# A change to a kernel

A Trainium2 kernel in Tile for eight cores. Each change is traced through the code before it is run; then its result is given, and at the end why.

## The inputs

From the reference program:

~~~python
kernel_name = 'mk_adj_preln_d2_adj_64_eb52b3'
_drawn_inputs = setup_float32
def setup_float32(seed: int = 0):
    np.random.seed(seed)
    _w = jnp.asarray
    def _rec_inputs():
        import jax
        import jax.numpy as jnp
        _gk = jax.random.key(0)
        x = -0.006082 + 1.001 * jax.random.normal(jax.random.fold_in(_gk, 1), (128, 128, 64), jnp.float32)
        _a = jax.random.bernoulli(jax.random.fold_in(_gk, 2), 0.0625, (128, 128, 128))
        _a = jnp.logical_or(_a, jnp.swapaxes(_a, -1, -2))
        _a = jnp.logical_or(_a, jnp.eye(128, dtype=bool))
        _af = _a.astype(jnp.float32)
        _af = _af * jax.random.uniform(jax.random.fold_in(_gk, 3), (128, 128, 128), jnp.float32, 0.05, 4.42607)
        adj = _af
        return x, adj
    x, adj = _rec_inputs()
    def _L0_gnn_setup():
        import jax, jax.numpy as jnp
        import numpy as np
        key = jax.random.key(0)
        ks = jax.random.split(key, 6)
        B, N, F, H, O = (2, 512, 64, 192, 64)
        x = jax.random.normal(ks[0], (B, N, F), dtype=jnp.float32)
        adj = jax.random.normal(ks[1], (B, N, N), dtype=jnp.float32)
        W1 = jax.random.normal(ks[2], (2 * F, H), dtype=jnp.float32) * (1.0 / np.sqrt(2 * F))
        b1 = jax.random.normal(ks[3], (H,), dtype=jnp.float32) * 0.02
        W2 = jax.random.normal(ks[4], (H, O), dtype=jnp.float32) * (1.0 / np.sqrt(H))
        b2 = jax.random.normal(ks[5], (O,), dtype=jnp.float32) * 0.02
        return {'x': x, 'adj': adj, 'W1': W1, 'b1': b1, 'W2': W2, 'b2': b2}
    _L0_gnn_all = _L0_gnn_setup()
    _L0_gnn_in = {k: v for k, v in _L0_gnn_all.items() if k in ('W1', 'b1', 'W2', 'b2', )}
    del _L0_gnn_all
    def _L1_gnn_setup():
        import jax, jax.numpy as jnp
        import numpy as np
        B, N, F_IN, F_OUT = (32, 2048, 64, 64)
        key = jax.random.key(0)
        k1, k2, k3 = jax.random.split(key, 3)
        vertices = jax.random.normal(k1, (B, N, F_IN), dtype=jnp.float32)
        g_mat = jax.random.uniform(k2, (B, N, N), dtype=jnp.float32)
        W = jax.random.normal(k3, (F_OUT, F_IN), dtype=jnp.float32) * (1.0 / np.sqrt(F_IN))
        return {'vertices': vertices, 'g_mat': g_mat, 'W': W}
    _L1_gnn_all = _L1_gnn_setup()
    _L1_gnn_in = {k: v for k, v in _L1_gnn_all.items() if k in ('W', )}
    del _L1_gnn_all
    return {
        "x": x,
        "adj": adj,
        "L0_gnn_W1": _L0_gnn_in["W1"],
        "L0_gnn_b1": _L0_gnn_in["b1"],
        "L0_gnn_W2": _L0_gnn_in["W2"],
        "L0_gnn_b2": _L0_gnn_in["b2"],
        "L1_gnn_W": _L1_gnn_in["W"],
    }
def setup_float32(seed=0):
    import zlib
    import numpy as np
    out = dict(_drawn_inputs(seed))
    spreads = {}
    factors = {}
    for name, (base, spread) in spreads.items():
        noise = np.random.default_rng([zlib.crc32(name.encode()), seed]).standard_normal(out[name].shape)
        drawn = base * np.exp(spread * noise) if base else spread * noise
        out[name] = jnp.asarray(drawn.astype(out[name].dtype))
    for name, factor in factors.items():
        out[name] = (out[name] * factor).astype(out[name].dtype)
    return out
def setup_inputs():
    return {k: jnp.asarray(v).astype(jnp.bfloat16) for k, v in setup_float32(0).items()}
~~~

## The kernel

This version passes the check below.

~~~python
from contextlib import ExitStack
import concourse.bass as bass
from concourse import mybir
from concourse.masks import make_identity, make_upper_triangular
BF = mybir.dt.bfloat16
F32 = mybir.dt.float32
ALU = mybir.AluOpType
ACTF = mybir.ActivationFunctionType
ENG = mybir.EngineType
NG = 16
NP = 8
F = 64
H = 192
T0 = 19
EB = 128
NON = 512.0
GROUPS = [[0], [1, 2], [3, 4], [5, 6], [7]]
SLOTG = [[0], [1, 2], [3, 4], [5, 6, 7]]
POOLT = ()
LAG = 3
FBP = 3
XH = T0 // 2
CHUNKS = ["A0", "B0", "A1", "B1", "XA", "XB", "L"]
def input_shard_spec():
    s = ("core_a", "core_b", "hbm")
    return {"x": (s, None, None), "adj": (s, None, None)}
def kernel(tc, ins, outs):
    nc = tc.nc
    x, adj, out = ins["x"], ins["adj"], outs[0]
    w1, b1, w2, b2, wl1 = (ins[k] for k in ("L0_gnn_W1", "L0_gnn_b1", "L0_gnn_W2", "L0_gnn_b2", "L1_gnn_W"))
    mm = nc.tensor.matmul
    kw = dict(skip_group_check=True)
    act = nc.scalar.activation
    dve, pool = nc.vector, nc.gpsimd
    with ExitStack() as es:
        cst = es.enter_context(tc.sbuf_pool(name="cst", bufs=1))
        wk = es.enter_context(tc.sbuf_pool(name="wk", bufs=2))
        wk3 = es.enter_context(tc.sbuf_pool(name="wk3", bufs=3))
        ev = es.enter_context(tc.sbuf_pool(name="ev", bufs=4))
        pg = es.enter_context(tc.psum_pool(name="pg", bufs=2))
        pa = es.enter_context(tc.psum_pool(name="pa", bufs=2))
        pm = es.enter_context(tc.psum_pool(name="pm", bufs=2))
        A = cst.tile([128, NG, 128], BF, name="A")
        X = cst.tile([128, NG, F], BF, name="X")
        W1 = cst.tile([128, 2, H], BF, name="W1")
        W2t = cst.tile([128, F], BF, name="W2t")
        W2bd = cst.tile([128, 128], BF, name="W2bd")
        Wn = cst.tile([128, 128], BF, name="Wn")
        b2r = cst.tile([128, 2, F], BF, name="b2r")
        b2p = cst.tile([128, 2, F], BF, name="b2p")
        b1b = cst.tile([128, 448], BF, name="b1b")
        h2s = [cst.tile([128, 192], BF, name=f"h2_{k}") for k in range(2)]
        b1T = cst.tile([128, 256], BF, name="b1T")
        W2x = cst.tile([128, F], BF, name="W2x")
        RC = cst.tile([128, 448], BF, name="RC")
        RN = cst.tile([128, 448], BF, name="RN")
        LP = cst.tile([128, 512], BF, name="LP")
        b1r = cst.tile([128, H], BF, name="b1r")
        VC = cst.tile([128, 128], BF, name="VC")
        ident = cst.tile([128, 128], BF, name="ident")
        tri = cst.tile([128, 128], BF, name="tri")
        stri = cst.tile([128, 128], BF, name="stri")
        trb = cst.tile([128, 128], BF, name="trb")
        iot = cst.tile([128, EB], F32, name="iot")
        iob = cst.tile([128, EB], F32, name="iob")
        o128 = cst.tile([128, 128], BF, name="o128")
        zero = cst.tile([128, 1], F32, name="zero")
        warm = cst.tile([128, 1], F32, name="warm")
        mhalf = cst.tile([128, NG], F32, name="mhalf")
        m128 = cst.tile([128, 128], BF, name="m128")
        one = cst.tile([128, 1], BF, name="one")
        S1 = cst.tile([128, H], BF, name="S1")
        W1bT = cst.tile([128, 256], BF, name="W1bT")
        WTbd = cst.tile([128, 128], BF, name="WTbd")
        XR = cst.tile([128, NG, F], F32, name="XR")
        adjT = cst.tile([128, NG * 128], BF, name="adjT")
        RK = cst.tile([128, NG * 128], BF, name="RK")
        mk = cst.tile([128, NG * 128], BF, name="mk")
        mvx = cst.tile([128, NG, 2], F32, name="mvx")
        rsx = cst.tile([128, NG], F32, name="rsx")
        mks = cst.tile([128, NG * 128], BF, name="mks")
        ne = cst.tile([128, NG], F32, name="ne")
        offs = cst.tile([128, 2, NG], F32, name="offs")
        offb = cst.tile([128, NG], BF, name="offb")
        E8 = [cst.tile([128, 8, 2, F], BF, name=f"E8_{p}") for p in range(NP)]
        def adj_load(eng, a, b):
            eng.dma_start(out=A[:, a:b, :], in_=adj[a:b].rearrange("g j k -> j g k"))
        def x_load(eng, a, b):
            eng.dma_start(out=X[:, a:b, :], in_=x[a:b].rearrange("g j f -> j g f"))
        def gcols(g, n=1):
            return slice(g * 128, (g + n) * 128)
        def layernorm_stats(xin, n, tag):
            st = wk.tile([128, n, 6], F32, name=f"st{tag}")
            mv = wk.tile([128, n, 2], F32, name=f"mv{tag}")
            for g in range(n):
                dve.bn_stats(out=st[:, g, :], in_=xin[:, g, :])
            for g in range(n):
                dve.bn_aggr(out=mv[:, g, :], in_=st[:, g, :])
            rs = wk.tile([128, n], F32, name=f"rs{tag}")
            pool.tensor_scalar(rs[:], mv[:, :, 1], 1e-5, None, op0=ALU.add)
            pool.tensor_tensor(rs[:], rs[:], mhalf[:, 0:n], op=ALU.pow)
            return mv, rs
        def ranks(grp):
            g0, n = 2 * grp[0], 2 * len(grp)
            c = gcols(g0, n)
            yield "P"
            pt = pm.tile([128, n * 128], BF, name="pt", tag="mp")
            for g in range(n):
                nc.tensor.transpose(pt[:, gcols(g)], A[:, g0 + g, :], ident[:])
            yield "E"
            act(adjT[:, c], pt[:], ACTF.Copy)
            yield "E"
            dve.tensor_scalar(mk[:, c], adjT[:, c], 0.0, None, op0=ALU.is_gt)
            yield "P"
            pr = pm.tile([128, n * 128], F32, name="pr", tag="mp")
            mm(pr[:], lhsT=trb[:], rhs=mk[:, c], start=True, stop=True)
            yield "E"
            act(RK[:, c], pr[:], ACTF.Copy, bias=NON)
            yield "E"
            dve.tensor_scalar(mks[:, c], RK[:, c], float(T0), None, op0=ALU.is_lt)
        def degrees(g0, n):
            yield "P"
            pd = pm.tile([128, n], F32, name="pd", tag="mp")
            for g in range(n):
                mm(pd[:, g : g + 1], lhsT=mk[:, gcols(g0 + g)], rhs=one[:], start=(g == 0), stop=True, **kw)
            yield "E"
            dve.tensor_scalar(ne[:, g0 : g0 + n], pd[:], float(T0), float(-T0), op0=ALU.min, op1=ALU.add)
            ov = wk.tile([128, n], BF, name="ov")
            dve.tensor_scalar(ov[:], pd[:], float(-T0), 0.0, op0=ALU.add, op1=ALU.max)
            yield "P"
            pf = pm.tile([128, 2, n], F32, name="pf", tag="mp")
            mm(pf[:, 0, :], lhsT=stri[:], rhs=ov[:], start=True, stop=True, **kw)
            mm(pf[:, 1, :], lhsT=tri[:], rhs=ov[:], start=False, stop=True, **kw)
            yield "E"
            act(offs[:, :, g0 : g0 + n], pf[:], ACTF.Copy)
            pool.tensor_copy(offb[:, g0 : g0 + n], offs[:, 0, g0 : g0 + n])
        def overflow_edges(grp, lohi, lob, res, pfx="", RK=RK):
            g0, n = 2 * grp[0], 2 * len(grp)
            pl = cst if pfx else wk
            yield "P"
            pk = pm.tile([128, n * 128], BF, name="pk", tag="mp")
            for g in range(n):
                nc.tensor.transpose(pk[:, gcols(g)], RK[:, gcols(g0 + g)], ident[:])
            yield "E"
            rkN = pl.tile([128, n, 128], BF, name=pfx + "rkN")
            act(rkN[:].rearrange("p g k -> p (g k)"), pk[:], ACTF.Copy)
            jl = pl.tile([128, n, EB], BF, name=pfx + "jl")
            jh = pl.tile([128, n, EB], BF, name=pfx + "jh")
            J = pl.tile([128, n, EB], BF, name=pfx + "J")
            for g in range(n):
                for k, t in ((0, jl), (1, jh)):
                    pool.tensor_scalar(t[:, g, :], iot[:], lohi[:, k, g0 + g : g0 + g + 1], None, op0=ALU.is_ge)
                pool.tensor_tensor(J[:, g, :], jl[:, g, :], jh[:, g, :], op=ALU.subtract)
                yield "E"
            yield "E"
            yield "P"
            pj = pm.tile([128, n * 128], BF, name="pj", tag="mp")
            for g in range(n):
                nc.tensor.transpose(pj[:, gcols(g)], J[:, g, :], ident[:])
            yield "E"
            JT = pl.tile([128, n, 128], BF, name=pfx + "JT")
            act(JT[:].rearrange("p g j -> p (g j)"), pj[:], ACTF.Copy)
            yield "P"
            pq = pm.tile([128, n, EB], F32, name="pq", tag="mp")
            for g in range(n):
                mm(pq[:, g, :], lhsT=rkN[:, g, :], rhs=J[:, g, :], start=(g == 0), stop=False, **kw)
                mm(pq[:, g, :], lhsT=lob[:, g0 + g : g0 + g + 1].broadcast_to([128, 128]), rhs=J[:, g, :], start=False, stop=True, **kw)
            yield "E"
            K = pl.tile([128, n, EB], BF, name=pfx + "K")
            dve.tensor_tensor(K[:], pq[:], iob[:].unsqueeze(1).broadcast_to([128, n, EB]), op=ALU.is_equal)
            for i, p in enumerate(grp):
                res[p] = (J, JT, K, 2 * i)
        def moments(g0, n):
            yield "E"
            st = wk.tile([128, n, 6], F32, name="sta")
            for g in range(0, n, 4):
                if g:
                    yield "E"
                m = min(g + 4, n)
                for u in range(g, m):
                    dve.bn_stats(out=st[:, u, :], in_=X[:, g0 + u, :])
                for u in range(g, m):
                    dve.bn_aggr(out=mvx[:, g0 + u, :], in_=st[:, u, :])
            c = slice(g0, g0 + n)
            pool.tensor_scalar(rsx[:, c], mvx[:, c, 1], 1e-5, None, op0=ALU.add)
            pool.tensor_tensor(rsx[:, c], rsx[:, c], mhalf[:, 0:n], op=ALU.pow)
        def nodes(p, res, pfx="", X=X, mvx=mvx, rsx=rsx):
            pl = cst if pfx else wk3
            yield "E"
            u = slice(2 * p, 2 * p + 2)
            hn = pl.tile([128, 2, F], BF, name=pfx + "hn")
            if p > 0:
                xm = pl.tile([128, 2, F], F32, name="xma")
                pool.tensor_tensor(xm[:], X[:, u, :], mvx[:, u, 0:1].broadcast_to([128, 2, F]), op=ALU.subtract)
                pool.tensor_tensor(hn[:], xm[:], rsx[:, u].unsqueeze(2).broadcast_to([128, 2, F]), op=ALU.mult)
                yield "E"
            else:
                for g in range(2):
                    dve.tensor_scalar(hn[:, g, :], X[:, 2 * p + g, :], mvx[:, 2 * p + g, 0:1], rsx[:, 2 * p + g : 2 * p + g + 1], op0=ALU.subtract, op1=ALU.mult)
            yield "P"
            ph = pm.tile([128, 128], BF, name="ph", tag="mp")
            nc.tensor.transpose(ph[:], hn[:].rearrange("p g f -> p (g f)"), ident[:])
            def bias():
                pc = pm.tile([128, 448], F32, name="pc", tag="mp")
                mm(pc[:], lhsT=m128[:], rhs=b1b[:], start=True, stop=False)
                return pc
            pc = bias() if p == 0 and not pfx else None
            yield "E"
            hT = pl.tile([128, 128], BF, name=pfx + "hT")
            dve.tensor_scalar(hT[:], ph[:], 0.0, None, op0=ALU.max)
            yield "P"
            pc = pc or bias()
            mm(pc[:], lhsT=hT[:], rhs=RC[:], start=False, stop=True)
            yield "E"
            C = pl.tile([128, 448], BF, name=pfx + "C")
            act(C[:], pc[:], ACTF.Copy)
            d = res.setdefault(p, {})
            d["C"], d["hT"] = C, hT
            if not pfx:
                yield "P"
                pat = pm.tile([128, 512], F32, name="pat", tag="mp")
                for b in range(4):
                    mm(pat[:, gcols(b)], lhsT=LP[:, gcols(b)], rhs=hT[:], start=True, stop=True, **kw)
                yield "E"
                aT = pl.tile([128, 512], BF, name="aT")
                act(aT[:], pat[:], ACTF.Copy)
                d["aT"] = aT
            yield "P"
            pan = pm.tile([128, 448], F32, name="pan", tag="mp")
            mm(pan[:], lhsT=hT[:], rhs=RN[:], start=True, stop=True)
            yield "E"
            AN = pl.tile([128, 448], BF, name=pfx + "AN")
            act(AN[:], pan[:], ACTF.Copy)
            if not pfx:
                ra = pl.tile([128, 512], BF, name="ra")
                dve.tensor_scalar(ra[:], aT[:], 0.0, None, op0=ALU.max)
                d["ra"] = ra
            d["AN"] = AN
        def overflow_add(p, ovf, nd, acc, pfx=""):
            J, JT, K, o = ovf[p]
            C, AN = nd[p]["C"], nd[p]["AN"]
            pl = cst if pfx else wk
            yield "P"
            pe = pm.tile([128, 384], F32, name="pe", tag="mp")
            for g in range(2):
                mm(pe[:, gcols(g)], lhsT=C[:, gcols(g)], rhs=K[:, o + g, :], start=(g == 0), stop=False, **kw)
                mm(pe[:, gcols(g)], lhsT=AN[:, gcols(g)], rhs=J[:, o + g, :], start=False, stop=True, **kw)
            for M, oh in ((C, K), (AN, J)):
                for g in range(2):
                    mm(pe[:, 256:384], lhsT=M[:, 256 + 64 * g : 384 + 64 * g], rhs=oh[:, o + g, :], start=False, stop=(M is AN and g == 1), **kw)
            yield "E"
            RO = pl.tile([128, 384], BF, name=pfx + "RO")
            act(RO[:], pe[:], ACTF.Relu, scale=-1.0)
            yield "P"
            py = pm.tile([128, 256], F32, name="py", tag="mp")
            mm(py[:, 0:64], lhsT=RO[:, 0:128], rhs=W2t[:], start=True, stop=False, **kw)
            mm(py[:, 64:128], lhsT=RO[:, 128:256], rhs=W2t[:], start=False, stop=False, **kw)
            mm(py[:, 0:128], lhsT=RO[:, 256:384], rhs=W2bd[:], start=False, stop=True, **kw)
            mm(py[:, 0:128], lhsT=o128[:], rhs=b2r[:].rearrange("p a f -> p (a f)"), start=False, stop=True, **kw)
            mm(py[:, 128:256], lhsT=nd[p]["hT"][:], rhs=VC[:], start=False, stop=False, **kw)
            mm(py[:, 128:256], lhsT=o128[:], rhs=b2p[:].rearrange("p a f -> p (a f)"), start=False, stop=True, **kw)
            yield "E"
            YD = pl.tile([128, 256], BF, name=pfx + "YD")
            act(YD[:], py[:], ACTF.Copy)
            Y, D = YD[:, 0:128], YD[:, 128:256]
            yield "P"
            if pfx:
                fa = pm.tile([128, 128], F32, name="fa", tag="mp")
                for g in range(2):
                    mm(fa[:, g * F : (g + 1) * F], lhsT=JT[:, o + g, :], rhs=Y[:, g * F : (g + 1) * F], start=(g == 0), stop=True, **kw)
                yield "E"
                dve.tensor_tensor(acc[p], fa[:].rearrange("p (g f) -> p g f", g=2), acc[p], op=ALU.add)
                return
            a, ra = acc[p], nd[p]["ra"]
            for g in range(2):
                o1, o2 = slice(g * F, (g + 1) * F), slice(128 + g * F, 128 + (g + 1) * F)
                mm(a[:, o1], lhsT=JT[:, o + g, :], rhs=Y[:, o1], start=False, stop=False, **kw)
                mm(a[:, o1], lhsT=mks[:, gcols(2 * p + g)], rhs=D[:, o1], start=False, stop=False, **kw)
                mm(a[:, o2], lhsT=ra[:, gcols(2 * g)], rhs=W2t[:], start=False, stop=False, **kw)
                mm(a[:, o2], lhsT=ra[:, gcols(2 * g + 1)], rhs=W2bd[:, 0:64], start=False, stop=True, **kw)
        def run(gen):
            for _ in gen:
                pass
        mx = []
        def fallback_count():
            allo = cst.tile([128, 1], F32, name="allo")
            dve.tensor_reduce(allo[:], offs[:, 1, :], axis=mybir.AxisListType.X, op=ALU.max)
            mxi = cst.tile([128, 1], mybir.dt.int32, name="mxi")
            dve.tensor_copy(mxi[:], allo[:])
            mx.append(mxi)
        def fallback():
            m = nc.values_load(mx[0][127:128, 0:1], min_val=0, max_val=128 * 128)
            with tc.If(m > EB, preferred_fallthrough_block=False):
                lohi = cst.tile([128, 2, 2], F32, name="lohi")
                lob = cst.tile([128, 2], BF, name="lob")
                fX = cst.tile([128, 2, F], BF, name="fX")
                fmv = cst.tile([128, 2, 2], F32, name="fmv")
                frs = cst.tile([128, 2], F32, name="frs")
                fRK = cst.tile([128, 256], BF, name="fRK")
                fS = cst.tile([128, 2, F], F32, name="fS")
                RKg = RK[:].rearrange("p (g j) -> p g j", g=NG)
                with tc.For_i(0, NG, 2) as g:
                    two = bass.ds(g, 2)
                    dve.tensor_copy(lohi[:], offs[:, :, two])
                    dve.tensor_copy(fX[:], X[:, two, :])
                    dve.tensor_copy(fmv[:], mvx[:, two, :])
                    dve.tensor_copy(frs[:], rsx[:, two])
                    dve.tensor_copy(fRK[:].rearrange("p (g j) -> p g j", g=2), RKg[:, two, :])
                    dve.memset(fS[:], 0.0)
                    with tc.For_i(EB, m, EB):
                        dve.tensor_scalar(lohi[:], lohi[:], float(-EB), None, op0=ALU.add)
                        dve.tensor_copy(lob[:], lohi[:, 0, :])
                        fo, fn = {}, {}
                        run(overflow_edges([0], lohi, lob, fo, "f", fRK))
                        run(nodes(0, fn, "f", fX, fmv, frs))
                        run(overflow_add(0, fo, fn, {0: fS[:]}, "f"))
                    dve.tensor_tensor(XR[:, two, :], XR[:, two, :], fS[:], op=ALU.add)
        def base(p, acc):
            a = acc[p]
            yield "E"
            for g in range(2):
                xr = XR[:, 2 * p + g, :]
                dve.scalar_tensor_tensor(xr, a[:, 128 + g * F : 192 + g * F], ne[:, 2 * p + g : 2 * p + g + 1], xr, op0=ALU.mult, op1=ALU.add)
            yield "E"
            xr = XR[:, 2 * p : 2 * p + 2, :]
            dve.tensor_tensor(xr, a[:, 0:128].rearrange("p (g f) -> p g f", g=2), xr, op=ALU.add)
        def tail(p, cc):
            xr = XR[:, 2 * p : 2 * p + 2, :]
            yield "E"
            mv, rs = layernorm_stats(xr, 2, "b")
            xm = wk.tile([128, 2, F], F32, name="xm")
            h2 = h2s[p % 2]
            (dve if p == NP - 1 else pool).tensor_tensor(xm[:], xr, mv[:, :, 0:1].broadcast_to([128, 2, F]), op=ALU.subtract)
            yield "E"
            if p < NP - 1:
                yield "E"
                yield "E"
            dve.scalar_tensor_tensor(h2[:].rearrange("p (a f) -> p a f", f=F)[:, 0:3:2, :], xm[:], 0.0, rs[:].unsqueeze(2).broadcast_to([128, 2, F]), op0=ALU.max, op1=ALU.mult)
            yield "P"
            pg2 = pm.tile([128, 128], F32, name="pg2", tag="mp")
            for g in range(2):
                mm(pg2[:], lhsT=h2[:, 64 * g : 64 * g + 128], rhs=adjT[:, gcols(2 * p + g)], start=(g == 0), stop=(g == 1))
            yield "E"
            agT = wk.tile([128, 128], BF, name="agT")
            act(agT[:], pg2[:], ACTF.Copy)
            yield "P"
            po = pm.tile([128, 128], F32, name="po", tag="mp")
            mm(po[:], lhsT=agT[:], rhs=WTbd[:], start=True, stop=True, **kw)
            yield "E"
            y = cst.tile([128, 2, F], BF, name=f"y{p}")
            dve.tensor_tensor(y[:], po[:].rearrange("p (g f) -> p g f", g=2), xr, op=ALU.add)
            cc.remote_dma_broadcast_einops(E8[p][:], y[:], remote_sem=cc.sems[p], repeat="R p g f -> S p R g f")
        G = {}
        gdone = {}
        of_pair = {p: gi for gi, grp in enumerate(GROUPS) for p in grp}
        slotg = {p: gi for gi, grp in enumerate(SLOTG) for p in grp}
        def slot(gi, t):
            grp = SLOTG[gi]
            n = 256 * len(grp)
            if gi not in G:
                G[gi] = wk.tile([128, T0, n], BF, name="G")
            rk = RK[:, 256 * grp[0] : 256 * grp[0] + n]
            (pool if gi and t in POOLT else dve).tensor_scalar(G[gi][:, t, :], rk, float(t), None, op0=ALU.is_equal)
            gdone[gi] = t + 1
        def slots_upto(gi, t):
            for u in range(gdone.get(gi, 0), t):
                slot(gi, u)
        acc, nd, ovf = {}, {}, {}
        def gather(p, ch):
            gi = slotg[p]
            slots_upto(gi, {"0": 8, "1": 16, "A": 2 * XH, "B": 2 * XH, "L": T0}[ch[-1]])
            j0 = 256 * SLOTG[gi].index(p)
            C = nd[p]["C"]
            gp = pg.tile([128, 8, 128], F32, name="gp")
            px = None
            def gsl(g, u, m):
                return G[gi][:, u : u + m, j0 + g * 128 : j0 + (g + 1) * 128]
            def halves(dst, g, u, m):
                cx = C[:, 256 + 128 * g : 320 + 128 * g]
                for k in range(2):
                    mm(dst(k), lhsT=cx, rhs=gsl(g, u + k * XH, m), start=True, stop=True, **kw)
            if ch == "L":
                for g in range(2):
                    mm(gp[:, 4 * g : 4 * g + 3, :], lhsT=C[:, gcols(g)], rhs=gsl(g, 16, 3), start=True, stop=True, **kw)
                for g in range(2):
                    halves(lambda k: gp[64 * k : 64 * k + 64, 4 * g + 3, :], g, 8, 1)
                px = pm.tile([128, 128], F32, name="px", tag="mp")
                for g in range(2):
                    mm(px[64 * g : 64 * g + 64, :], lhsT=C[:, 256 + 128 * g : 320 + 128 * g], rhs=gsl(g, T0 - 1, 1), start=True, stop=True, **kw)
            elif ch[0] == "X":
                for u in (0, 4):
                    halves(lambda k: gp[64 * k : 64 * k + 64, u : u + 4, :], "AB".index(ch[1]), u, 4)
            else:
                g, t0 = "AB".index(ch[0]), 8 * int(ch[1])
                for u in (0, 4):
                    mm(gp[:, u : u + 4, :], lhsT=C[:, gcols(g)], rhs=gsl(g, t0 + u, 4), start=True, stop=True, **kw)
            return gp, px
        def evac(p, ch, gp):
            gp, px = gp
            Et = ev.tile([128, 8, 128], BF, name="E")
            act(Et[:], gp[:], ACTF.Copy)
            Em = None
            if px is not None:
                Em = wk.tile([128, 128], BF, name="Em")
                act(Em[:], px[:], ACTF.Copy)
            return Et, Em
        def slotmax(p, ch, Et):
            Et, Em = Et
            aT = nd[p]["aT"]
            R = ev.tile([128, 8, 128], BF, name="R")
            Rm = None
            if ch == "L":
                for g in range(2):
                    dve.tensor_tensor(R[:, 4 * g : 4 * g + 3, :], Et[:, 4 * g : 4 * g + 3, :], aT[:, gcols(2 * g)].unsqueeze(1).broadcast_to([128, 3, 128]), op=ALU.max)
                dve.tensor_tensor(R[:, 3:8:4, :], Et[:, 3:8:4, :], aT[:].rearrange("p (a j) -> p a j", a=4)[:, 1:4:2, :], op=ALU.max)
                Rm = wk.tile([128, 128], BF, name="Rm")
                for g in range(2):
                    h = slice(64 * g, 64 * g + 64)
                    dve.tensor_tensor(Rm[h, :], Em[h, :], aT[h, gcols(2 * g + 1)], op=ALU.max)
            else:
                b = {"A": 0, "B": 2}.get(ch[0], 1 if ch == "XA" else 3)
                dve.tensor_tensor(R[:], Et[:], aT[:, gcols(b)].unsqueeze(1).broadcast_to([128, 8, 128]), op=ALU.max)
            return R, Rm
        def slotsum(p, ch, R):
            R, Rm = R
            first = p not in acc
            if first:
                acc[p] = pa.tile([128, 512], F32, name="acc")
            a = acc[p]
            for u in range(8):
                if ch == "L":
                    g, w = u // 4, W2x if u % 4 == 3 else W2t
                elif ch[0] == "X":
                    g, w = "AB".index(ch[1]), W2x
                else:
                    g, w = "AB".index(ch[0]), W2t
                mm(a[:, g * F : (g + 1) * F], lhsT=R[:, u, :], rhs=w[:], start=first and u == 0, stop=False, **kw)
            if Rm is not None:
                mm(a[:, 0:128], lhsT=Rm[:], rhs=W2bd[:], start=False, stop=False, **kw)
        order = {ENG.PE, ENG.Activation, ENG.DVE, ENG.Pool}
        with tc.collective(replica_groups=[list(range(8))], shared_outs=[e[:] for e in E8], sems=8) as cc, tc.manual_schedule(engines=order):
            adj_load(nc.sync, 0, 2)
            for d in (0, 64):
                nc.scalar.dma_start(out=W1[d : d + 64, :, :], in_=w1[:, :].rearrange("(a f) h -> f a h", a=2))
            x_load(nc.sync, 0, 2)
            make_identity(nc, ident[:])
            make_upper_triangular(nc, tri[:])
            dve.memset(zero[:], 0.0)
            dve.memset(Wn[:], 0.0)
            for t in (RC, LP):
                dve.memset(t[:], 0.0)
            act(warm[:], zero[:], ACTF.Copy)
            nc.sync.dma_start(out=b1r[:], in_=b1[:].unsqueeze(0).broadcast_to([128, H]))
            nc.sync.dma_start(out=W2t[:], in_=w2[0:128, :])
            for d in (0, 64):
                nc.sync.dma_start(out=W2x[d : d + 64, :], in_=w2[128:192, :])
            adj_load(nc.sync, 2, 6)
            x_load(nc.sync, 2, 16)
            nc.sync.dma_start(out=b2r[:], in_=b2[:].unsqueeze(0).unsqueeze(0).broadcast_to([128, 2, F]))
            for d in (0, 64):
                nc.sync.dma_start(out=Wn[d : d + 64, d : d + 64], in_=wl1[:, :])
            adj_load(nc.sync, 6, 10)
            adj_load(nc.sync, 10, 16)
            dve.tensor_tensor(stri[:], tri[:], ident[:], op=ALU.subtract)
            dve.scalar_tensor_tensor(trb[:], ident[:], -NON, stri[:], op0=ALU.mult, op1=ALU.add)
            pool.memset(m128[:], -1.0 / 128.0)
            pool.memset(mhalf[:], -0.5)
            pool.memset(b1b[:, 320:384], 0.0)
            def upto(gen, k):
                for _ in range(k):
                    next(gen, None)
            rg, lg, ng = ranks(GROUPS[0]), moments(0, 2), nodes(0, nd)
            upto(rg, 2)
            run(lg)
            upto(rg, 2)
            dve.tensor_tensor(S1[:], W1[:, 0, :], W1[:, 1, :], op=ALU.add)
            for g in range(2):
                h = slice(64 * g, 64 * g + 64)
                act(RC[h, gcols(g)], W1[h, 1, 0:128], ACTF.Copy)
                act(RC[h, 256 + 128 * g : 320 + 128 * g], W1[h, 1, 128:H], ACTF.Copy)
                pool.tensor_copy(b1b[:, gcols(g)], b1r[:, 0:128])
                pool.tensor_copy(b1b[:, 256 + 128 * g : 320 + 128 * g], b1r[:, 128:H])
            upto(rg, 1)
            upto(ng, 2)
            run(rg)
            for g in range(2):
                h = slice(64 * g, 64 * g + 64)
                dve.tensor_copy(LP[h, gcols(2 * g)], S1[h, 0:128])
                dve.tensor_copy(LP[h, gcols(2 * g + 1)].rearrange("p (a f) -> p a f", a=2), S1[h, 128:H].unsqueeze(1).broadcast_to([64, 2, 64]))
            pool.memset(RN[:], 0.0)
            pool.memset(o128[:], 1.0 / 128.0)
            pool.memset(one[:], 1.0)
            for g in range(2):
                h = slice(64 * g, 64 * g + 64)
                pool.tensor_scalar(RN[h, gcols(g)], S1[h, 0:128], -1.0, None, op0=ALU.mult)
                pool.tensor_scalar(RN[h, 256 + 128 * g : 320 + 128 * g], S1[h, 128:H], -1.0, None, op0=ALU.mult)
            pool.iota(iot[:], pattern=[[1, EB]], base=0, channel_multiplier=0, allow_small_or_imprecise_dtypes=True)
            pool.iota(iob[:], pattern=[[1, EB]], base=T0, channel_multiplier=0, allow_small_or_imprecise_dtypes=True)
            pool.memset(W2bd[:], 0.0)
            for d in (0, 64):
                pool.tensor_copy(W2bd[d : d + 64, d : d + 64], W2x[d : d + 64, :])
            for t in h2s:
                pool.memset(t[:], 0.0)
            pool.dma_start(out=XR[:], in_=x.rearrange("g j f -> j g f"))
            upto(ng, 3)
            slots_upto(0, 4)
            upto(ng, 2)
            upto(ng, 1)
            slots_upto(0, 8)
            def weights():
                yield "P"
                pw = pm.tile([128, 640], BF, name="pw", tag="mp")
                nc.tensor.transpose(pw[:, 384:512], b1r[:, 0:128], ident[:])
                nc.tensor.transpose(pw[0:64, 512:640], b1r[:, 128:H], ident[:])
                nc.tensor.transpose(pw[:, 0:128], W1[:, 1, 0:128], ident[:])
                nc.tensor.transpose(pw[0:64, 128:256], W1[:, 1, 128:H], ident[:])
                nc.tensor.transpose(pw[:, 256:384], Wn[:], ident[:])
                yield "E"
                act(W1bT[:, 0:128], pw[:, 0:128], ACTF.Copy)
                act(W1bT[0:64, 128:256], pw[0:64, 128:256], ACTF.Copy)
                act(WTbd[:], pw[:, 256:384], ACTF.Copy)
                dve.tensor_copy(b1T[:, 0:128], pw[:, 384:512])
                dve.tensor_copy(b1T[0:64, 128:256], pw[0:64, 512:640])
                dve.memset(VC[:], 0.0)
                yield "P"
                pv = pm.tile([128, 2, F], F32, name="pv", tag="mp")
                for k, wT in enumerate((W1bT, b1T)):
                    mm(pv[:, k, :], lhsT=wT[:, 0:128], rhs=W2t[:], start=(k == 0), stop=False, **kw)
                    mm(pv[:, k, :], lhsT=wT[0:64, 128:256], rhs=W2bd[0:64, 0:64], start=False, stop=True, **kw)
                yield "E"
                for d in (0, 64):
                    act(VC[d : d + 64, d : d + 64], pv[d : d + 64, 0, :], ACTF.Copy, scale=-1.0)
                dve.tensor_tensor(b2p[:], pv[:, 1:2, :].broadcast_to([128, 2, F]), b2r[:], op=ALU.add)
            side = []
            done = set()
            def both(a, b):
                yield from a
                yield from b
            def add(key, gen, *needs):
                side.append([key, gen, None, needs])
            def ready(st):
                if not all(k in done for k in st[3]):
                    return None
                if st[2] is None:
                    st[2] = next(st[1])
                return st[2]
            def advance(st):
                st[2] = next(st[1], None)
                if st[2] is None:
                    side.remove(st)
                    done.add(st[0])
            def force(*keys):
                for st in list(side):
                    if st[0] in keys and st in side:
                        force(*st[3])
                        ready(st)
                        while st in side:
                            advance(st)
            def phase(ph, limit):
                k = 0
                for st in list(side):
                    if k == limit:
                        break
                    if ready(st) == ph:
                        advance(st)
                        k += 1
            add("w", weights())
            side.append(["n0", ng, "P", ("w",)])
            add("ln", moments(2, NG - 2))
            add("r1", ranks(GROUPS[1]))
            add("d0", degrees(0, 2))
            add("n1", nodes(1, nd), "ln")
            add("e0", overflow_edges(GROUPS[0], offs, offb, ovf), "d0")
            for k in range(2, len(GROUPS)):
                add(f"r{k}", ranks(GROUPS[k]))
            add("d1", degrees(2, NG - 2), *[f"r{k}" for k in range(1, len(GROUPS))])
            flow = [(p, ch) for p in range(NP) for ch in CHUNKS]
            N = len(flow)
            nchk = len(CHUNKS)
            gp, Et, R = {}, {}, {}
            for i in range(N + LAG):
                p, c = divmod(i, nchk)
                if i < N:
                    gi = of_pair[p]
                    if c == 0:
                        if p:
                            force(f"n{p}", *[f"r{of_pair[q]}" for q in SLOTG[slotg[p]]])
                        if p == FBP:
                            fallback()
                            done.add("fb")
                        add(f"o{p}", overflow_add(p, ovf, nd, acc), f"e{gi}", f"n{p}", f"s{p}")
                        if p == 0:
                            add("e1", overflow_edges(GROUPS[1], offs, offb, ovf), "d1")
                        elif p + 1 < NP:
                            add(f"n{p + 1}", nodes(p + 1, nd), "ln")
                            if gi + 1 < len(GROUPS) and GROUPS[gi][0] == p:
                                add(f"e{gi + 1}", overflow_edges(GROUPS[gi + 1], offs, offb, ovf), "d1")
                    if p == FBP - 1 and c == 2:
                        force("d1")
                        fallback_count()
                    gp[i] = gather(*flow[i])
                phase("P", 2)
                if i >= LAG:
                    q, d = divmod(i - LAG, nchk)
                    if d == 0 and q >= 2:
                        force(f"b{q - 2}")
                    slotsum(*flow[i - LAG], R.pop(i - LAG))
                    if d == 0:
                        done.add(f"s{q}")
                    if d == nchk - 1:
                        side.insert(0, [f"b{q}", base(q, acc), None, (f"o{q}", "d1")])
                        side.insert(1, [f"t{q}", tail(q, cc), None, (f"b{q}", f"t{q - 1}" if q else "fb")])
                if i < N:
                    Et[i] = evac(*flow[i], gp.pop(i))
                if 1 <= i <= N:
                    R[i - 1] = slotmax(*flow[i - 1], Et.pop(i - 1))
                phase("E", 99)
                if i < N:
                    si = slotg[p]
                    grp = SLOTG[si]
                    if gdone[si] < T0:
                        slots_upto(si, min(T0, gdone[si] + 2))
                    elif si + 1 < len(SLOTG) and all(f"r{of_pair[q]}" in done for q in SLOTG[si + 1]):
                        k = (p - grp[0]) * nchk + c + 1
                        slots_upto(si + 1, -(-T0 * k // (nchk * len(grp))))
            while side:
                phase("P", 2)
                phase("E", 99)
            ov = out.rearrange("(r g) j f -> j r g f", r=8)
            for p in range(NP):
                cc.wait_inc(cc.sems[p], 16, acquire=[E8[p][:]])
                for g in range(2):
                    nc.sync.dma_start(out=ov[:, :, 2 * p + g, :], in_=E8[p][:, :, g, :])
~~~

## The check

Each version is built for the chip and then run in the instruction-level simulator with its race detector on. The run must end, and the outputs must be finite and agree with the reference within bounds. A version can fail by a data race, a semaphore race, a deadlock, NaN or inf, wrong values, a read of memory that it has not written, or a refusal by the build. The simulator fills memory that was never written with NaN and refuses most reads of bytes that still belong to an earlier tile. Tile gives a tile its slot at its first write; tiles of one tag take their slots in the order in which the code first writes them, while other ready work may be reordered; a deadlock over slots is found when the kernel is built.

## Change 1, to the kernel above

~~~diff
--- before.py
+++ after.py
@@ -46,8 +46,7 @@
         W2t = cst.tile([128, F], BF, name="W2t")
         W2bd = cst.tile([128, 128], BF, name="W2bd")
         Wn = cst.tile([128, 128], BF, name="Wn")
-        b2r = cst.tile([128, 2, F], BF, name="b2r")
-        b2p = cst.tile([128, 2, F], BF, name="b2p")
+        b22 = cst.tile([128, 256], BF, name="b22")
         b1b = cst.tile([128, 448], BF, name="b1b")
         h2s = [cst.tile([128, 192], BF, name=f"h2_{k}") for k in range(2)]
         b1T = cst.tile([128, 256], BF, name="b1T")
@@ -173,10 +172,10 @@
         def moments(g0, n):
             yield "E"
             st = wk.tile([128, n, 6], F32, name="sta")
-            for g in range(0, n, 4):
+            for g in range(0, n, 2):
                 if g:
                     yield "E"
-                m = min(g + 4, n)
+                m = min(g + 2, n)
                 for u in range(g, m):
                     dve.bn_stats(out=st[:, u, :], in_=X[:, g0 + u, :])
                 for u in range(g, m):
@@ -204,16 +203,24 @@
                 pc = pm.tile([128, 448], F32, name="pc", tag="mp")
                 mm(pc[:], lhsT=m128[:], rhs=b1b[:], start=True, stop=False)
                 return pc
+            late = p >= 3
             pc = bias() if p == 0 and not pfx else None
             yield "E"
             hT = pl.tile([128, 128], BF, name=pfx + "hT")
             dve.tensor_scalar(hT[:], ph[:], 0.0, None, op0=ALU.max)
             yield "P"
-            pc = pc or bias()
-            mm(pc[:], lhsT=hT[:], rhs=RC[:], start=False, stop=True)
+            if late:
+                pc = pm.tile([128, 448], F32, name="pc", tag="mp")
+                mm(pc[:], lhsT=hT[:], rhs=RC[:], start=True, stop=True)
+            else:
+                pc = pc or bias()
+                mm(pc[:], lhsT=hT[:], rhs=RC[:], start=False, stop=True)
             yield "E"
             C = pl.tile([128, 448], BF, name=pfx + "C")
-            act(C[:], pc[:], ACTF.Copy)
+            if late:
+                dve.tensor_tensor(C[:], pc[:], b1b[:], op=ALU.subtract)
+            else:
+                act(C[:], pc[:], ACTF.Copy)
             d = res.setdefault(p, {})
             d["C"], d["hT"] = C, hT
             if not pfx:
@@ -256,12 +263,16 @@
             mm(py[:, 0:64], lhsT=RO[:, 0:128], rhs=W2t[:], start=True, stop=False, **kw)
             mm(py[:, 64:128], lhsT=RO[:, 128:256], rhs=W2t[:], start=False, stop=False, **kw)
             mm(py[:, 0:128], lhsT=RO[:, 256:384], rhs=W2bd[:], start=False, stop=True, **kw)
-            mm(py[:, 0:128], lhsT=o128[:], rhs=b2r[:].rearrange("p a f -> p (a f)"), start=False, stop=True, **kw)
-            mm(py[:, 128:256], lhsT=nd[p]["hT"][:], rhs=VC[:], start=False, stop=False, **kw)
-            mm(py[:, 128:256], lhsT=o128[:], rhs=b2p[:].rearrange("p a f -> p (a f)"), start=False, stop=True, **kw)
+            late = p >= 3
+            mm(py[:, 128:256], lhsT=nd[p]["hT"][:], rhs=VC[:], start=False, stop=late, **kw)
+            if not late:
+                mm(py[:], lhsT=o128[:], rhs=b22[:], start=False, stop=True, **kw)
             yield "E"
             YD = pl.tile([128, 256], BF, name=pfx + "YD")
-            act(YD[:], py[:], ACTF.Copy)
+            if late:
+                dve.tensor_tensor(YD[:], py[:], b22[:], op=ALU.add)
+            else:
+                act(YD[:], py[:], ACTF.Copy)
             Y, D = YD[:, 0:128], YD[:, 128:256]
             yield "P"
             if pfx:
@@ -399,28 +410,26 @@
             gp, px = gp
             Et = ev.tile([128, 8, 128], BF, name="E")
             act(Et[:], gp[:], ACTF.Copy)
-            Em = None
-            if px is not None:
-                Em = wk.tile([128, 128], BF, name="Em")
-                act(Em[:], px[:], ACTF.Copy)
-            return Et, Em
+            return Et, px
         def slotmax(p, ch, Et):
-            Et, Em = Et
+            Et, Rm = Et
             aT = nd[p]["aT"]
             R = ev.tile([128, 8, 128], BF, name="R")
-            Rm = None
             if ch == "L":
                 for g in range(2):
                     dve.tensor_tensor(R[:, 4 * g : 4 * g + 3, :], Et[:, 4 * g : 4 * g + 3, :], aT[:, gcols(2 * g)].unsqueeze(1).broadcast_to([128, 3, 128]), op=ALU.max)
                 dve.tensor_tensor(R[:, 3:8:4, :], Et[:, 3:8:4, :], aT[:].rearrange("p (a j) -> p a j", a=4)[:, 1:4:2, :], op=ALU.max)
-                Rm = wk.tile([128, 128], BF, name="Rm")
-                for g in range(2):
-                    h = slice(64 * g, 64 * g + 64)
-                    dve.tensor_tensor(Rm[h, :], Em[h, :], aT[h, gcols(2 * g + 1)], op=ALU.max)
             else:
                 b = {"A": 0, "B": 2}.get(ch[0], 1 if ch == "XA" else 3)
                 dve.tensor_tensor(R[:], Et[:], aT[:, gcols(b)].unsqueeze(1).broadcast_to([128, 8, 128]), op=ALU.max)
             return R, Rm
+        def lastmax(p, px):
+            aT = nd[p]["aT"]
+            Rm = wk.tile([128, 128], BF, name="Rm")
+            for g in range(2):
+                h = slice(64 * g, 64 * g + 64)
+                dve.tensor_tensor(Rm[h, :], px[h, :], aT[h, gcols(2 * g + 1)], op=ALU.max)
+            return Rm
         def slotsum(p, ch, R):
             R, Rm = R
             first = p not in acc
@@ -456,7 +465,7 @@
                 nc.sync.dma_start(out=W2x[d : d + 64, :], in_=w2[128:192, :])
             adj_load(nc.sync, 2, 6)
             x_load(nc.sync, 2, 16)
-            nc.sync.dma_start(out=b2r[:], in_=b2[:].unsqueeze(0).unsqueeze(0).broadcast_to([128, 2, F]))
+            nc.sync.dma_start(out=b22[:, 0:128].rearrange("p (a f) -> p a f", a=2), in_=b2[:].unsqueeze(0).unsqueeze(0).broadcast_to([128, 2, F]))
             for d in (0, 64):
                 nc.sync.dma_start(out=Wn[d : d + 64, d : d + 64], in_=wl1[:, :])
             adj_load(nc.sync, 6, 10)
@@ -530,7 +539,7 @@
                 yield "E"
                 for d in (0, 64):
                     act(VC[d : d + 64, d : d + 64], pv[d : d + 64, 0, :], ACTF.Copy, scale=-1.0)
-                dve.tensor_tensor(b2p[:], pv[:, 1:2, :].broadcast_to([128, 2, F]), b2r[:], op=ALU.add)
+                dve.tensor_tensor(b22[:, 128:256].rearrange("p (a f) -> p a f", a=2), pv[:, 1:2, :].broadcast_to([128, 2, F]), b22[:, 0:128].rearrange("p (a f) -> p a f", a=2), op=ALU.add)
             side = []
             done = set()
             def both(a, b):
@@ -566,13 +575,14 @@
                         k += 1
             add("w", weights())
             side.append(["n0", ng, "P", ("w",)])
-            add("ln", moments(2, NG - 2))
+            add("l1", moments(2, 2))
             add("r1", ranks(GROUPS[1]))
             add("d0", degrees(0, 2))
-            add("n1", nodes(1, nd), "ln")
+            add("n1", nodes(1, nd), "l1")
             add("e0", overflow_edges(GROUPS[0], offs, offb, ovf), "d0")
             for k in range(2, len(GROUPS)):
                 add(f"r{k}", ranks(GROUPS[k]))
+            add("ln", moments(4, NG - 4), "n1")
             add("d1", degrees(2, NG - 2), *[f"r{k}" for k in range(1, len(GROUPS))])
             flow = [(p, ch) for p in range(NP) for ch in CHUNKS]
             N = len(flow)
@@ -593,7 +603,7 @@
                             add("e1", overflow_edges(GROUPS[1], offs, offb, ovf), "d1")
                         elif p + 1 < NP:
                             add(f"n{p + 1}", nodes(p + 1, nd), "ln")
-                            if gi + 1 < len(GROUPS) and GROUPS[gi][0] == p:
+                            if gi + 1 < len(GROUPS) and GROUPS[gi][-1] == p:
                                 add(f"e{gi + 1}", overflow_edges(GROUPS[gi + 1], offs, offb, ovf), "d1")
                     if p == FBP - 1 and c == 2:
                         force("d1")
@@ -609,17 +619,19 @@
                         done.add(f"s{q}")
                     if d == nchk - 1:
                         side.insert(0, [f"b{q}", base(q, acc), None, (f"o{q}", "d1")])
-                        side.insert(1, [f"t{q}", tail(q, cc), None, (f"b{q}", f"t{q - 1}" if q else "fb")])
+                        side.insert(1, [f"t{q}", tail(q, cc), None, (f"b{q}", f"t{q - 1}" if 0 < q <= FBP else "fb")])
                 if i < N:
                     Et[i] = evac(*flow[i], gp.pop(i))
                 if 1 <= i <= N:
                     R[i - 1] = slotmax(*flow[i - 1], Et.pop(i - 1))
+                if i < N and Et[i][1] is not None:
+                    Et[i] = Et[i][0], lastmax(p, Et[i][1])
                 phase("E", 99)
                 if i < N:
                     si = slotg[p]
                     grp = SLOTG[si]
                     if gdone[si] < T0:
-                        slots_upto(si, min(T0, gdone[si] + 2))
+                        slots_upto(si, min(T0, gdone[si] + 4))
                     elif si + 1 < len(SLOTG) and all(f"r{of_pair[q]}" in done for q in SLOTG[si + 1]):
                         k = (p - grp[0]) * nchk + c + 1
                         slots_upto(si + 1, -(-T0 * k // (nchk * len(grp))))
~~~

### Trace

1. Hunks in diff order.
   - `b2r`/`b2p` (two [128,2,64] BF) become `b22` [128,256] BF.
   - `moments` steps by 2 groups instead of 4.
   - `nodes`: for p>=3, `pc` has no bias matmul and DVE subtracts `b1b`.
   - `overflow_add`: one bias matmul over all of `py`, or for p>=3 a DVE add of `b22`.
   - `evac`/`slotmax`: `Em` is gone; new `lastmax` reads `px` (PSUM, tag "mp") on DVE into `Rm`.
   - The b2 DMA and the `weights` add write the halves of `b22`.
   - `side`: "l1"=moments(2,2), and "ln"=moments(4,12) after "n1".
   - `e{gi+1}` is added at the last pair of a group.
   - `t{q}` for q>=4 needs "fb" instead of `t{q-1}`.
   - `lastmax` runs before `phase("E")`.
   - The slot rate goes from 2 to 4.

2. Who fills `b22`? The sync DMA writes 0:128 with b2 on all partitions. `weights` writes 128:256 as `pv[:, 1:2, :]` plus `b22[:, 0:128]`. The add has one PSUM input and one SBUF input, and its output is disjoint from its input. Its readers sit in `overflow_add`; "w" stands first in `side`, and o0 needs n0, which needs "w". o1 and o2 need e1, which needs d1, forced only at i=16, long after "w". Every byte is written in program order before its read, and Tile orders the engines.

3. Is the full-width bias matmul right under the has_written rule? `py` is 1 KiB of one bank. `py[:, 0:64]` with start=True clears the bank's bits; columns 64:128 then overwrite, and `W2bd` adds over 0:128. `py[:, 128:256]` with `VC` finds clear bits and overwrites. By then every column's bit is set, so `mm(py[:], lhsT=o128[:], rhs=b22[:], start=False` adds, as the Trainium skill states for set bits. The weight 1/128 over 128 equal rows gives b2 and b2p. For p>=3, DVE adds `b22` directly; its rows are equal on all partitions because the columns of `b1T` all hold b1. Values match.

4. Late `nodes`: `m128` is -1/128, so the early form gives hT·RC - b1. The late form subtracts `b1b`, whose columns 0:320 and 384:448 are copied and 320:384 zeroed before the flow. `start=True` now sits on the hT matmul, so no stale sum joins. The DVE operands are [128,448] fp32 PSUM and BF SBUF, with BF SBUF output. The fallback calls p=0, which is not late, and there `pc or bias()` still runs.

5. `moments`: (2,2) fills groups 2 and 3, exactly n1's `u = slice(2,4)`. (4,12) fills 4..15 in six steps, the last g=10, m=12. n2 and later need "ln"; at i=14 `force("n2")` forces "ln", whose need n1 was forced at i=7. The fallback at i=21 reads all of `mvx`, complete by then. There is no cycle: l1, n1, ln, n2.

6. Can `px` held for DVE block the two "mp" slots? At c=6, PE writes gp, then px, and then `phase("P", 2)` may write two more tiles; the second may have to wait for px's slot. px is released by `lastmax`. Before it on DVE stand the slots of this gather and `slotmax(i-1)`, which reads Et[i-1], evacuated by ACT in the previous iteration. R[i-1] reuses R[i-5], whose `slotsum` was emitted in iteration i-2. None of these waits on this iteration's PE work after px. In that iteration d = (i-3) mod 7 = 3, so no `force(b…)` intervenes. PE waits, DVE proceeds, PE resumes: no cycle.

7. `lastmax` operands: for g=1, px, aT and Rm all start at partition 64, with one PSUM and one SBUF input. All of px's rows 0:64 and 64:128 are written by the two matmuls. `aT` of pair p is emitted before `slotmax(p, "A0")`. `Et[i]` becomes (Et, Rm) before `slotmax` takes it at i+1; for i=55 that is i=56=N, inside `1 <= i <= N`. `Rm` has two slots and one use per 7 iterations, read three iterations later. The value skips one BF rounding, which is harmless.

8. Edges: e1 is added at p=0, e2 at p=2, e3 at p=4, e4 at p=6 (7<8 holds). o3 is ready once s3 is done at i=24, and e2 runs from about i=16. o7 has s7 at i=52, with e4 from 42. J, JT and K have two wk slots, so e3 takes e1's slot, read by o1 and o2. Could e3 write J before o2 is emitted? By `force("b1")` at i=24 at the latest e1 and o1 are complete; o2 has three P stages and stands ahead in the list, taking at the latest about i=25 to 27, while e3 first runs at 28. e2 and e4 reuse slots of e0 and e2 whose readers o0 and o4 come well earlier. Every addition is later than before, which widens the margin.

9. Tails no longer chain from q=4. Does `h2s[p % 2]` get overwritten in program order? A tail with `p < NP - 1` started at s writes h2 at s+3, reads it on PE at s+4 and sends at s+5. t0 starts at 21 (fb), t1 at 27, t2 at 33, t3 at 39, since a newer tail stands before an older one in the list. b4 is inserted at i=37 and ends at 38 at the earliest, so t4 starts at 38 and writes h2s[0] at 41. t2 wrote it at 36 and read it at 37. t3 writes h2s[1] at 42 and reads at 43; t5 starts no earlier than 45 and writes at 48. t6 and t7 come seven iterations after each. Distinct halves overlap, and the same half does not.

10. With t3 and t4 overlapping, xm, mv, rs and agT each have two slots, and t2's last reads of them are emitted by 38. P demand at 43 is t4's po and t3's pg2, within the limit of 2. The sends go out as 4 before 3, but each pair has its own `cc.sems[p]`, `E8[p]` and `y{p}`, and all cores run the same order. "fb" still precedes every tail: directly for 0 and 4..7, through the chain for 1..3.

11. Slot rate: for si=0, gdone goes 8, 12, 16, 19, capped by `min`. After that, SLOTG[1] is built only once r1 is in `done`, so RK is present. The second G slot is free then, and G[2] reuses G[0] only after p=0's gathers.

12. Weighing: the `b22` sums, the late biases, the moments split and the edges all close. The riskiest new access is t4's write to `h2s[0]` without the chain. It is closed by `side.insert(1, ...)` at i=37 together with t2's earlier read at 37. Next is px held for DVE, closed by `lastmax` standing behind only `slotmax(i-1)`. The forecast is that the check is met.

Verdict before the run: it passes the check (chance of passing: 88 in 100).

### Result

The version passed the check.

## Why change 1 passed

A near version deadlocked:

~~~text
concourse.bass_interp.DeadlockException: Deadlock detected!
Tile pk_1059 (needed by I-1019, BassTileConditionalBlock from kernel.py::304) is waiting for a slot of tag 'mp' of pool 'pm' (bufs=2); only 1 of that tag's slots is held (by px_971), but this control-flow block can't start until as many are free as its body uses.
If the tiles on a line above must be live at the same time, raise bufs= for their tag or give some of them another tag.
Core 0, ins I-1126, InstMatmult from kernel.py::407 deadlocked waiting for instruction I-1019, BassTileConditionalBlock from kernel.py::304 to start in instruction I-1126
[cut]
~~~

From that version to this one:

~~~diff
--- before.py
+++ after.py
@@ -413,20 +413,22 @@
             return Et, px
         def slotmax(p, ch, Et):
-            Et, Em = Et
+            Et, Rm = Et
             aT = nd[p]["aT"]
             R = ev.tile([128, 8, 128], BF, name="R")
-            Rm = None
             if ch == "L":
                 for g in range(2):
                     dve.tensor_tensor(R[:, 4 * g : 4 * g + 3, :], Et[:, 4 * g : 4 * g + 3, :], aT[:, gcols(2 * g)].unsqueeze(1).broadcast_to([128, 3, 128]), op=ALU.max)
                 dve.tensor_tensor(R[:, 3:8:4, :], Et[:, 3:8:4, :], aT[:].rearrange("p (a j) -> p a j", a=4)[:, 1:4:2, :], op=ALU.max)
-                Rm = wk.tile([128, 128], BF, name="Rm")
-                for g in range(2):
-                    h = slice(64 * g, 64 * g + 64)
-                    dve.tensor_tensor(Rm[h, :], Em[h, :], aT[h, gcols(2 * g + 1)], op=ALU.max)
             else:
                 b = {"A": 0, "B": 2}.get(ch[0], 1 if ch == "XA" else 3)
                 dve.tensor_tensor(R[:], Et[:], aT[:, gcols(b)].unsqueeze(1).broadcast_to([128, 8, 128]), op=ALU.max)
             return R, Rm
+        def lastmax(p, px):
+            aT = nd[p]["aT"]
+            Rm = wk.tile([128, 128], BF, name="Rm")
+            for g in range(2):
+                h = slice(64 * g, 64 * g + 64)
+                dve.tensor_tensor(Rm[h, :], px[h, :], aT[h, gcols(2 * g + 1)], op=ALU.max)
+            return Rm
         def slotsum(p, ch, R):
             R, Rm = R
@@ -623,4 +625,6 @@
                 if 1 <= i <= N:
                     R[i - 1] = slotmax(*flow[i - 1], Et.pop(i - 1))
+                if i < N and Et[i][1] is not None:
+                    Et[i] = Et[i][0], lastmax(p, Et[i][1])
                 phase("E", 99)
                 if i < N:
~~~

The easiest place to break is pair 2's `px` at i=20, where `ch == "L"`. At i=21 (p=3=`FBP`, c=0), `fallback()` emits `tc.If(m > EB, ...)` before `gather` and before `slotmax` of chunk 20. The rule comes from the near version's message: a control-flow block cannot start until as many slots of tag 'mp' are free as its body uses. Its body uses that tag through `overflow_edges`, `nodes` and `overflow_add`.

In the near version `evac` returned `px` as `Et, px`, and its only reader stood in `slotmax`: `dve.tensor_tensor(Rm[h, :], Em[h, :], ...)`. For chunk 20 that runs at i=21, behind the block. So `px_971` (this tile: the `px` of pairs 0 and 1 are read before the block, and those of later pairs are written after it) held one of 2 slots, the block waited for that slot, and the release stood after the block. I-1126, a matmul that likely belongs to the i=21 gather, is reported waiting for I-1019.

This version reads `px` in `lastmax(p, Et[i][1])`, called in the iteration that wrote it, after `slotmax` of the previous chunk and before `phase("E", 99)`. At i=20 that lies ahead of the block, so the slot is released. The original kernel was protected by `act(Em[:], px[:], ACTF.Copy)` in `evac`, also in the same iteration.

On a chip. No chip run of this version is shown, and a pass in the simulator leaves that open.

The trace in hindsight. Step 6 asked the right question, whether `px` can starve tag 'mp', and rightly named `lastmax` as the release. It tested only PE against DVE inside the L iteration. Steps 4 and 5 mention the fallback, but no step weighed that its conditional block, emitted at i=21, needs slots of tag 'mp' free before it can start, which is where the near version deadlocked, so the pass forecast rests on the right line with its main reason missing.

One clause is false: step 8's "Every addition is later than before" does not hold for `e1`, which both versions add at p=0; `e2`, `e3` and `e4` do move later, so the step's conclusion is not affected.

Steps 8 and 9 depend on estimated trips ("about i=16", "25 to 27", tails at 33 and 39). The pass settles for this build and simulator run that J/JT/K slot reuse and the unchained tails raise no deadlock or race; exact trip numbers are not run.

To carry over. When a change lets a PSUM tile be read directly instead of copied out at once, check whether an `If` block whose body uses the same tag is emitted between the tile's write and its last read: by the message, the block waits for enough free slots.
